# A change to a kernel

A Trainium2 kernel in raw Bass. Each change is traced through the code before it is run; then its result is given, and at the end why.

## The inputs

From the reference program:

~~~python
kernel_name = 'mk_flamingo_gated_d1_seqx_r4_f62d6f'
~~~

The reference program's inputs, by name, type and shape:

~~~text
x: float32 [16, 100, 512]
ctx_2048: float32 [16, 361, 512]
mask_BxS2_bf1: bool [16, 361]
g_xattn: float32 [1]
g_ffn: float32 [1]
L0_xattn_Wq: float32 [512, 512]
L0_xattn_Wk: float32 [512, 128]
L0_xattn_Wv: float32 [512, 128]
L0_xattn_Wo: float32 [512, 512]
L0_ffn_w_gate: float32 [2048, 512]
L0_ffn_w_up: float32 [2048, 512]
L0_ffn_w_down: float32 [512, 2048]
L0_ffn_ln_weight: float32 [2048]
~~~

## The kernel

This version passes the check below. Parts that the changes do not touch are left out, as marked.

~~~python
from contextlib import ExitStack
import concourse.bass as bass
from concourse import mybir
F32 = mybir.dt.float32
F32R = mybir.dt.float32r
BF16 = mybir.dt.bfloat16
U8 = mybir.dt.uint8
U16 = mybir.dt.uint16
ALU = mybir.AluOpType
ACT = mybir.ActivationFunctionType
AX_X = mybir.AxisListType.X
P = 128
B, SQ, D = 16, 100, 512
SK = 361
SKP = SK + 1
CT_BUFS = 3
G, HPG, DH = 4, 4, 32
H = G * HPG
HQ = HPG * SQ
C = D // P
CTW = C * SK + 1
F = 2048
FC = F // P
NJ = F // 512
T = B * SQ
NT, TAIL = T // P, T % P
KT = 121
KT_AT = [0, 120, 240]
KT_USED = [120, 120, 121]
UNITS = len(KT_AT) * G
PAIRS = H // 2
ROWS_S = 3 * DH + 5
# ... lines 33 to 36 left out
QN = WCH * F // QCH
MASKED = float(2 ** 100)
ROUND = float(1.5 * 2 ** 23)
# ... lines 40 to 43 left out
SCORES_AT = {8 + i: (i // 4, 2 * (i % 4)) for i in range(8)}
QK_STEPS = {5: 0, 9: 1, 13: 2}
SLOTS = 4
LATE_SLOT = 3
STEPS = B + 2
# ... lines 49 to 54 stand in the diff
          3: [("t", 2, 11), ("pv", 2, 1)],
          4: [("t", 1, 0)],
          5: [("t", 1, 1), ("t", 1, 2), ("pv", 2, 2)],
          6: [("t", 1, 3)],
          7: []}
def flamingo_block(nc, x, ctx_t, mask, gates, wq, wk, wv, wo, w_ffn, ln_w, alibi_q, alibi_k, eye, out):
# ... lines 61 to 73 left out
    def over(start, *specs):
        got = []
        for name, shape, dt in specs:
            got.append(at(start, name, shape, dt))
            start += size(shape, dt)
        return got, start
# ... lines 80 to 86 left out
    o_t = new("o_t", [P, HPG, T], F32)
# ... lines 88 to 118 left out
    (xl0, xl1, xt0), e = over(r_v, ("xl0", [P, C, HQ], F32R), ("xl1", [P, C, HQ], F32R), ("xt0", [SQ, XG, D], F32))
    assert e <= r_c
    (xh0, xt1), r_x = over(r_p, ("xh0", [P, C, HQ], F32R), ("xt1", [SQ, XG, D], F32))
# ... lines 122 to 124 left out
    nm_q = new("nm_q", [SQ, 2 * H], F32R)
    nm_t = new("nm_t", [2 * H, SQ], F32R)
    row_max = [new(f"row_max{i}", [SQ, H], F32) for i in range(2)]
    inv_sum = new("inv_sum", [P, HQ], F32)
    sum_kept = new("sum_kept", [P, HQ], F32)
# ... lines 130 to 132 left out
    (aq_f,), e = over(r_x, ("aq_f", [ROWS, G, HQ], F32))
    (mask_u, mask_r), e = over(e, ("mask_u", [B, SK], U8), ("mask_r", [B, SK], F32R))
    assert e <= end_all
    (ak_f,), e = over(r_i, ("ak_f", [ROWS, G, SKP], F32))
    assert e <= r_a
    (wo_f, wo_h, wo_l), e = over(
        r_wo, ("wo_f", [P, HPG, D], F32), ("wo_h", [P, HPG, D], F32R), ("wo_l", [P, HPG, D], F32R))
    assert e <= r_i
    (oh, ol), e = over(r_wo, ("oh", [P, HPG, P], F32R), ("ol", [P, HPG, P], F32R))
    (lnw,), e = over(r_i, ("lnw", [P, F], F32))
    assert e <= r_a
    (xb0, xb1, x1_0, x1_1, xd, xq_f, xq, act0, act1, ident_b), e = over(
        r_v, ("xb0", [P, D], F32), ("xb1", [P, D], F32), ("x1_0", [P, D], F32), ("x1_1", [P, D], F32),
# ... lines 146 to 155 stand in the diff
    def cols(n):
        used[0] += n
        assert used[0] <= small.shape[1]
        return small[:, used[0] - n:used[0]]
    gate_in, gate_t = cols(2), cols(2)
    minus_half, minus_round = cols(1), cols(1)
    round_mid, minus_mid = cols(1), cols(1)
    round_up = cols(1)
# ... lines 164 to 172 left out
    f_ssq, f_zmax = cols(2), cols(2)
    f_cc, f_var, f_r, f_f, f_zm, f_ym, f_yi = (cols(1) for _ in range(7))
    f_half = cols(2)
    f_qs, f_dq = [cols(1), cols(1)], [cols(1), cols(1)]
# ... lines 177 to 182 left out
    with ctx:
        def psum(name, shape):
            return ctx.enter_context(nc.psum_tensor(name, shape, F32))
        def sem(name):
            return ctx.enter_context(nc.semaphore(name))
        bank = [psum(f"bank{i}", [P, 512]) for i in range(4)]
        wide = [psum(f"wide{i}", [P, 2, 512]) for i in range(2)]
# ... lines 190 to 223 left out
        s_done, s_maxed = sem("s_done"), sem("s_maxed")
        nm_split, nm_turned, nm_ready, nm_in = sem("nm_split"), sem("nm_turned"), sem("nm_ready"), sem("nm_in")
        st_done, exp_done = sem("st_done"), sem("exp_done")
        pv_done, o_ready = sem("pv_done"), sem("o_ready")
        log_ready, inv_ready, newton_step = sem("log_ready"), sem("inv_ready"), sem("newton_step")
        o_copied = sem("o_copied")
# ... lines 230 to 235 stand in the diff
        xd_ready, scale_step, scales_ready, c_ready = sem("xd_ready"), sem("scale_step"), sem("scales_ready"), sem("c_ready")
        ident_set = sem("ident_set")
        xq_rounded, xq_turned, xq_ready = sem("xq_rounded"), sem("xq_turned"), sem("xq_ready")
        gu_done, silu_done, h_done = sem("gu_done"), sem("silu_done"), sem("h_done")
        sq_done, z_done, zmax_done = sem("sq_done"), sem("z_done"), sem("zmax_done")
        rms_step, rms_sum_set, rms_var_set, rms_set = sem("rms_step"), sem("rms_sum_set"), sem("rms_var_set"), sem("rms_set")
        qs_ready, dq_ready = sem("qs_ready"), sem("dq_ready")
        x1_kept = sem("x1_kept")
        y_rounded = sem("y_rounded")
        y_whole = [sem(f"y_whole{n}") for n in range(2)]
        y_turned = [sem(f"y_turned{n}") for n in range(2)]
        down_done, out_ready = sem("down_done"), sem("out_ready")
        out_stored = [sem(f"out_stored{i}") for i in range(2)]
        def pairs_loop(eng, first, count, step):
            with eng.Fori(0, count // 2) as i:
                for j in range(2):
                    step(i * 2 + (first + j), (first + j) % 2, i + (first + j) // 2)
# ... lines 253 to 258 left out
        def ffn_steps(eng, step):
            for t in range(3):
                step(t, t % 2, t // 2)
# ... lines 262 to 266 left out
        def _(sp):
# ... lines 268 to 332 left out
            def attention_step(b):
# ... lines 334 to 337 left out
                elif b > 2:
                    store_max(b - 1)
                if 2 <= b < B - 2:
                    sp.wait_ge(st_done, (b - 1) * UNITS)
# ... lines 342 to 344 left out
            def load_xb(t, par, rows=P):
                if not (isinstance(t, int) and t < 2):
                    sp.wait_ge(x1_ready, t - 1)
# ... lines 348 to 356 left out
            sp.dma_start(lnw[:, :], ln_w.rearrange("(a n) -> a n", a=1).broadcast_to([P, F])).then_inc(lnw_in, 16)
            def store_out(t, par, rows=P):
                sp.wait_ge(out_ready, t + 1)
                sp.dma_start(out_rows[bass.ds(t * P, rows)], ob[par][0:rows, :]).then_inc(out_stored[par], 16)
# ... lines 361 to 375 stand in the diff
                    load_xb(t + 2, t % 2, P if t + 2 < NT else TAIL)
                if t == 1:
                    sp.wait_ge(pv_done, B * 3)
# ... lines 379 to 385 stand in the diff
        @block.gpsimd
        def _(pool):
            def passed():
                pool.sem_inc(pool_passed, 1)
            def x_rstd(s, par, turn):
                pool.wait_ge(mv_done, (s + 1) * XG)
                passed()
                nc.gpsimd.tensor_scalar(var_eps[par][0:SQ, :], mv[par][0:SQ, 1:2 * XG:2], LN_EPS, None, ALU.add).then_inc(var_set, 1)
                pool.wait_ge(var_set, s + 1)
                nc.gpsimd.tensor_tensor(rstd[par][0:SQ, :], var_eps[par][0:SQ, :],
                                        minus_half[0:SQ, :].broadcast_to([SQ, XG]), ALU.pow).then_inc(rstd_set, 1)
# ... lines 397 to 409 left out
            def quantise(n):
                buf = quant_in[n % 2][:, :]
                pool.wait_ge(quant_loaded[n % 2], (n // 2 + 1) * 16)
                nc.gpsimd.tensor_scalar(buf, buf, w_scale[:, n // 8:n // 8 + 1], ROUND, ALU.mult, ALU.add).then_inc(quant_step, 1)
                pool.wait_ge(quant_step, n * 2 + 1)
                nc.gpsimd.tensor_scalar(buf, buf, ROUND + 1.0, ROUND - 1.0, ALU.min, ALU.max).then_inc(quant_step, 1)
# ... lines 416 to 428 left out
            def ln_rstd(t, rows=P):
                pool.wait_ge(ln_step, t * 2 + 2)
                passed()
                nc.gpsimd.tensor_scalar(f_ve[0:rows], f_mv[0:rows, 1:2], LN_EPS, None, ALU.add).then_inc(f_rstd_set, 1)
                pool.wait_ge(f_rstd_set, t * 2 + 1)
                nc.gpsimd.tensor_tensor(f_rstd[0:rows], f_ve[0:rows], minus_half[0:rows], ALU.pow).then_inc(f_rstd_set, 1)
# ... lines 435 to 440 left out
            def weigh(t, par, blocks, rows=P):
                for j in blocks:
                    if j == 0 and not (isinstance(t, int) and t < 2):
                        pool.wait_ge(y_whole[0], t - 1)
                        pool.wait_ge(y_whole[1], t - 1)
                    pool.wait_ge(h_done, t * NJ + (j + 1))
                    c = slice(512 * j, 512 * j + 512)
                    nc.gpsimd.tensor_tensor(z[par][0:rows, c], h[0:rows, c], lnw[0:rows, c], ALU.mult).then_inc(z_done, 1)
            def y_first(t, par, rows=P):
                pool.wait_ge(y_rounded, t * 2 + 1)
                if not (isinstance(t, int) and t == 0):
                    pool.wait_ge(y_turned[0], t * 16)
                passed()
                nc.gpsimd.tensor_scalar(y_int[0:rows, 0:F // 2], z[par][0:rows, 0:F // 2], -ROUND, 1.0, ALU.add, ALU.mult).then_inc(y_whole[0], 1)
            def rms(t, rows=P):
                pool.wait_ge(rms_sum_set, t + 1)
                passed()
                nc.gpsimd.tensor_scalar(f_var[0:rows], f_cc[0:rows], RMS_EPS, None, ALU.add).then_inc(rms_var_set, 1)
                pool.wait_ge(rms_var_set, t + 1)
                nc.gpsimd.tensor_tensor(f_r[0:rows], f_var[0:rows], minus_half[0:rows], ALU.pow).then_inc(rms_set, 1)
            def keep_x1(t, par, turn, rows=P):
                pool.wait_ge(x1_ready, t + 1)
                if not (isinstance(t, int) and t < 2):
                    pool.wait_ge(out_stored[par], turn * 16)
                passed()
                nc.gpsimd.tensor_copy(ob[par][0:rows, :], x1[par][0:rows, :]).then_inc(x1_kept, 1)
            def ffn_step(t, par, turn, rows=P, ahead=P, ahead2=P):
                weigh(t, par, (0,), rows)
# ... lines 469 to 475 stand in the diff
                weigh(t, par, (2, 3), rows)
                rms(t, rows)
                keep_x1(t, par, turn, rows)
# ... lines 479 to 499 stand in the diff
                return nc.scalar.activation(dst, src, ACT.Identity, scale=scale)
            def x_high(s):
                for c in range(C):
                    act.wait_ge(xt_done, s * C + (c + 1))
                    if c == 0 and s > 1:
                        act.wait_ge(q_done, (s - 1) * HPG)
                    copy_high(xh[s % 2][:, c, :], bank[c][:, 0:HQ]).then_inc(xh_ready, 1)
# ... lines 507 to 513 left out
            def sum_abs(n):
                buf = abs_buffer(n)
                act.wait_ge(abs_loaded[buf], 16 * abs_count(n))
                nc.scalar.activation(abs_bufs[buf][:, :], abs_bufs[buf][:, :], ACT.Abs,
                                     accum_out=w_abs[:, n:n + 1]).then_inc(abs_done, 1)
            def q_high(s, heads):
                for h in heads:
                    act.wait_ge(q_done, s * HPG + (h + 1))
                    if h == 0 and s > 1:
                        act.wait_ge(q_stored[s % 2], 16 * XG * (s // 2))
                    copy_high(qhl[s % 2][:, :, 0, h * SQ:(h + 1) * SQ], bank4[h][:, 0:HQ].rearrange("p (b q) -> p b q", b=XG),
                              scale=float(DH) ** -0.5).then_inc(qh_ready, 1)
# ... lines 526 to 553 left out
            def ctx_step(b):
# ... lines 555 to 559 left out
                copy_high(v_all[:, b, :], bank[2 + b % 2][0:KT, 0:3 * P]).then_inc(v_ready, 1)
                act.wait_ge(k_done, b + 1)
                copy_high(k_all[:, b, 0, :], bank[b % 2][:, 0:SKP]).then_inc(kh_ready, 1)
# ... lines 563 to 566 left out
            def exps(b, *units):
                for j in units:
                    act.wait_ge(st_done, b * UNITS + (j + 1))
                    if j % G == 0 and b > 0:
                        act.wait_ge(pv_done, b * 3 - (2 - j // G))
                    nc.scalar.activation(p_t[:, j, :], bank[j % 2][0:KT, 0:HQ], ACT.Exp).then_inc(exp_done, 1)
            def turned_max(b):
# ... lines 574 to 576 left out
                copy_high(nm_t[:, :], wide[1][0:2 * H, 0, 400:400 + SQ]).then_inc(nm_ready, 1)
            def keep_pv(b):
                act.wait_ge(pv_done, b * 3 + 3)
                if b > 0:
                    act.wait_ge(newton_step, b * 2 - 1)
                nc.scalar.activation(sum_kept[:, :], bank[3][:, 0:HQ], ACT.Identity).then_inc(o_copied, 1)
                nc.scalar.activation(o_t[:, :, b * SQ:(b + 1) * SQ], bank[2][:, 0:HQ].rearrange("p (h q) -> p h q", h=HPG),
                                     ACT.Identity).then_inc(o_copied, 1)
            def log_sums(b):
                act.wait_ge(o_copied, b * 2 + 1)
                if not (isinstance(b, int) and b == 0):
                    act.wait_ge(o_ready, b)
                nc.scalar.activation(log_sum[:, :], sum_kept[:, :], ACT.Ln).then_inc(log_ready, 1)
            def inverse_sums(b):
# ... lines 591 to 598 stand in the diff
                    op = copy_high(oh[:, :, r:r + rows], o_t[:, :, bass.ds(t * P, rows)])
                op.then_inc(oh_ready, 1)
            def xq_round(t, rows=P):
                act.wait_ge(scales_ready, t + 1)
                if not (isinstance(t, int) and t == 0):
                    act.wait_ge(xq_turned, t)
                nc.scalar.activation(xq_f[0:rows, :], xd[0:rows, :], ACT.Identity, bias=round_mid[0:rows],
                                     scale=f_s[0:rows]).then_inc(xq_rounded, 1)
            def xq_out(t, rows=P):
                act.wait_ge(xq_turned, t + 1)
                turned = (wide[1][:, 0, :] if isinstance(t, int) and t == 0 else bank[2][:, :]).bitcast(U16)
                nc.scalar.activation(xq[:, :, 0:rows], turned[:, 0:C * P].rearrange("p (c n) -> p c n", c=C)[:, :, 0:rows],
                                     ACT.Identity, bias=minus_mid).then_inc(xq_ready, 1)
            def attention_step(b):
                if b >= 2:
                    exps(b - 2, 4, 5)
                if b >= 3:
                    log_sums(b - 3)
                    inverse_sums(b - 3)
                if 2 <= b <= B:
                    turned_max(b - 1)
                if b == B + 1:
# ... lines 621 to 633 stand in the diff
            for b in range(B):
                ctx_step(b)
                if b == 12:
                    turned_max(0)
            for b in range(1, STEPS):
                attention_step(b)
                if b == 9:
                    act.wait_ge(wo_in, 16)
                    copy_high(wo_h[:, :, :], wo_f[:, :, :]).then_inc(wo_high, 1)
# ... lines 643 to 650 stand in the diff
                act.wait_ge(gu_done, t * NJ + (j + 1))
                if not (isinstance(t, int) and t == 0 and j < 2):
                    act.wait_ge(h_done, t * NJ + (j - 1))
                nc.scalar.activation(silu_g[j % 2][0:rows, :], wide[j % 2][0:rows, 0, :], ACT.Silu,
                                     scale=f_cg[par][0:rows]).then_inc(silu_done, 1)
            def square(t, n, rows):
                act.wait_ge(h_done, t * NJ + 2 * (n + 1))
                if not (isinstance(t, int) and t == 0 and n == 0):
                    act.wait_ge(sq_done, t * 2 + n)
                if n == 0 and not (isinstance(t, int) and t == 0):
                    act.wait_ge(rms_sum_set, t)
                nc.scalar.activation(sq_junk[0:rows, :], h[0:rows, F // 2 * n:F // 2 * (n + 1)], ACT.Square,
                                     accum_out=f_ssq[0:rows, n:n + 1]).then_inc(sq_done, 1)
            def y_round(t, par, n, rows=P):
                if n == 0:
                    act.wait_ge(qs_ready, t + 1)
                half = z[par][0:rows, F // 2 * n:F // 2 * (n + 1)]
                nc.scalar.activation(half, half, ACT.Identity, bias=round_up[0:rows],
                                     scale=f_qs[par][0:rows]).then_inc(y_rounded, 1)
            def y_second(t, par, rows=P):
                act.wait_ge(y_rounded, t * 2 + 2)
                if not (isinstance(t, int) and t == 0):
# ... lines 673 to 679 stand in the diff
                silu(t, par, 0, rows)
# ... lines 681 to 686 stand in the diff
                square(t, 0, rows)
                if ahead2:
                    o_high(t + 2, ahead2)
                silu(t, par, 2, rows)
                silu(t, par, 3, rows)
                if ahead:
# ... lines 693 to 713 stand in the diff
            nc.vector.memset(minus_round, -ROUND)
            nc.vector.memset(round_mid, ROUND + MIDDLE)
            nc.vector.memset(round_up, ROUND)
# ... lines 717 to 722 left out
            def stats_x(s, par):
                if s > 0:
                    dve.wait_ge(x_in[par], 16 * ((s + 1) // 2))
                for k in range(XG):
                    if s == 0:
                        dve.wait_ge(x_first[k], 16)
                    nc.vector.bn_stats(bn6[par][0:SQ, 6 * k:6 * k + 6], xt[par][:, k, :]).then_inc(bn_done, 1)
                for k in range(XG):
                    dve.wait_ge(bn_done, XG * s + k + 1)
                    nc.vector.bn_aggr(mv[par][0:SQ, 2 * k:2 * k + 2], bn6[par][0:SQ, 6 * k:6 * k + 6]).then_inc(mv_done, 1)
            def norm_x(s, par):
                dve.wait_ge(rstd_set, s + 1)
                for k in range(XG):
                    nc.vector.tensor_scalar(xt[par][:, k, :], xt[par][:, k, :], mv[par][0:SQ, 2 * k:2 * k + 1],
                                            rstd[par][0:SQ, k:k + 1], ALU.subtract, ALU.mult).then_inc(xn_ready, 1)
            def x_low(s):
                for c in range(C):
                    dve.wait_ge(xh_ready, s * C + c + 1)
                    nc.vector.tensor_tensor(xl[s % 2][:, c, :], bank[c][:, 0:HQ], xh[s % 2][:, c, :].bitcast(F32), ALU.subtract).then_inc(xl_ready, 1)
# ... lines 742 to 796 left out
            def largest_scores(b, u):
                dve.wait_ge(s_done, b * PAIRS + (u + 1))
                nc.vector.tensor_reduce(row_max[b % 2][:, 2 * u:2 * u + 2], wide[u % 2][0:SQ, :, 0:SK], AX_X, ALU.max).then_inc(s_maxed, 1)
            def split_max(b):
                dve.wait_ge(s_maxed, b * PAIRS + PAIRS)
                if b > 0:
                    dve.wait_ge(nm_turned, b)
                nc.vector.tensor_scalar(nm_q[:, 0:H], row_max[b % 2][:, :], -1.0, None, ALU.mult).then_inc(nm_split, 1)
                dve.wait_ge(nm_split, b * 2 + 1)
                nc.vector.scalar_tensor_tensor(out=nm_q[:, H:2 * H], in0=row_max[b % 2][:, :], scalar=-1.0,
                                               in1=nm_q[:, 0:H].bitcast(F32), op0=ALU.mult, op1=ALU.subtract).then_inc(nm_split, 1)
            def normalise(b, step):
                if step == 0:
                    dve.wait_ge(inv_ready, b + 1)
                    nc.vector.tensor_tensor(log_sum[:, :], sum_kept[:, :], inv_sum[:, :], ALU.mult).then_inc(newton_step, 1)
                elif step == 1:
                    dve.wait_ge(newton_step, b * 2 + 1)
                    nc.vector.scalar_tensor_tensor(out=log_sum[:, :], in0=log_sum[:, :], scalar=2.0, in1=inv_sum[:, :],
                                                   op0=ALU.subtract, op1=ALU.mult).then_inc(newton_step, 1)
                else:
                    dve.wait_ge(newton_step, b * 2 + 2)
                    o = o_t[:, :, bass.ds(b * SQ, SQ)]
                    nc.vector.scalar_tensor_tensor(out=o, in0=o, scalar=-1.0, in1=log_sum[:, :].rearrange("p (h q) -> p h q", h=HPG),
                                                   op0=ALU.mult, op1=ALU.mult).then_inc(o_ready, 1)
            for b in range(B):
# ... lines 822 to 824 left out
                if b in SCORES_AT:
                    old, first = SCORES_AT[b]
                    for u in range(first, first + 2):
# ... lines 828 to 833 stand in the diff
            for b in range(2, B):
                for u in range(PAIRS):
                    largest_scores(b, u)
                    if b >= 3:
                        for step in NORMALISE_BEHIND.get(u, ()):
                            normalise(b - 3, step)
# ... lines 840 to 843 left out
            def residual(t, par, turn, rows=P):
                r = slice(0, rows)
                dve.wait_ge(wo_done, t + 1)
# ... lines 847 to 853 stand in the diff
                dve.wait_ge(x1_ready, t + 1)
                nc.vector.bn_stats(f_bn[0:rows], x1[par][0:rows, :]).then_inc(ln_step, 1)
            def x1_mean_var(t, rows=P):
                dve.wait_ge(ln_step, t * 2 + 1)
                dve.sem_inc(dve_passed, 1)
                nc.vector.bn_aggr(f_mv[0:rows], f_bn[0:rows]).then_inc(ln_step, 1)
            def center(t, par, rows=P):
                r = slice(0, rows)
                dve.wait_ge(ln_step, t * 2 + 2)
                if not (isinstance(t, int) and t == 0):
                    dve.wait_ge(xq_rounded, t)
                nc.vector.tensor_scalar(xd[r, :], x1[par][r, :], f_mv[r, 0:1], None, ALU.subtract).then_inc(xd_ready, 1)
            def xd_largest(t, rows=P):
                r = slice(0, rows)
                dve.wait_ge(xd_ready, t + 1)
                nc.vector.tensor_reduce(f_am[r], xd[r, :], AX_X, ALU.max, apply_absolute_value=True).then_inc(scale_step, 1)
            def xq_scales(t, par, rows=P):
                r = slice(0, rows)
                dve.wait_ge(f_rstd_set, t * 2 + 2)
                dve.wait_ge(scale_step, t * 3 + 1)
                nc.vector.tensor_scalar(f_amc[r], f_am[r], f_rstd[r], Q_EPS, ALU.mult, ALU.max).then_inc(scale_step, 1)
                dve.wait_ge(scale_step, t * 3 + 2)
                nc.vector.reciprocal(f_inv[r], f_amc[r]).then_inc(scale_step, 1)
                nc.vector.tensor_scalar(f_cg[par][r], f_amc[r], w_g[r], None, ALU.mult).then_inc(c_ready, 1)
                dve.wait_ge(scale_step, t * 3 + 3)
                nc.vector.tensor_scalar(f_s[r], f_inv[r], f_rstd[r], 127.0, ALU.mult, ALU.mult).then_inc(scales_ready, 1)
            def h_factors(t, par, rows=P):
                r = slice(0, rows)
                nc.vector.tensor_scalar(f_c[par][r], f_amc[r], w_u[r], None, ALU.mult).then_inc(c_ready, 1)
                dve.wait_ge(c_ready, t * 3 + 2)
                nc.vector.tensor_scalar(f_c2[par][r], f_c[par][r], f_c[par][r], 1.0 / F, ALU.mult, ALU.mult).then_inc(c_ready, 1)
# ... lines 885 to 891 left out
            def largest(t, par, n, rows=P):
                r = slice(0, rows)
                dve.wait_ge(z_done, t * NJ + 2 * (n + 1))
                nc.vector.tensor_reduce(f_zmax[r, n:n + 1], z[par][r, F // 2 * n:F // 2 * (n + 1)], AX_X, ALU.max,
                                        apply_absolute_value=True).then_inc(zmax_done, 1)
            def mean_square(t, par, rows=P):
                r = slice(0, rows)
                dve.wait_ge(sq_done, t * 2 + 2)
                dve.wait_ge(c_ready, t * 3 + 3)
                nc.vector.tensor_scalar(f_cc[r], f_ssq[r, 0:1], f_ssq[r, 1:2], f_c2[par][r], ALU.add, ALU.mult).then_inc(rms_sum_set, 1)
            def whole_largest(t, rows=P):
                r = slice(0, rows)
                dve.wait_ge(zmax_done, t * 2 + 2)
                nc.vector.tensor_reduce(f_zm[r], f_zmax[r], AX_X, ALU.max).then_inc(rms_step, 1)
            def h_scales(t, par, rows=P):
                r = slice(0, rows)
                n = t * 4
                dve.wait_ge(rms_set, t + 1)
                nc.vector.tensor_scalar(f_f[r], f_r[r], f_c[par][r], None, ALU.mult).then_inc(rms_step, 1)
                dve.wait_ge(rms_step, n + 2)
                nc.vector.tensor_scalar(f_ym[r], f_zm[r], f_f[r], Q_EPS, ALU.mult, ALU.max).then_inc(rms_step, 1)
                dve.wait_ge(rms_step, n + 3)
                nc.vector.reciprocal(f_yi[r], f_ym[r]).then_inc(rms_step, 1)
                nc.vector.tensor_scalar(f_dq[par][r], f_ym[r], w_dg[r], None, ALU.mult).then_inc(dq_ready, 1)
                dve.wait_ge(rms_step, n + 4)
                nc.vector.tensor_scalar(f_qs[par][r], f_yi[r], f_f[r], 127.0, ALU.mult, ALU.mult).then_inc(qs_ready, 1)
            def second_sublayer(t, par, rows=P):
                r = slice(0, rows)
                dve.wait_ge(down_done, t + 1)
                dve.wait_ge(x1_kept, t + 1)
# ... lines 922 to 941 stand in the diff
                whole_largest(t, rows)
                h_scales(t, par, rows)
                if not (isinstance(t, int) and t == 0):
                    second_sublayer(t - 1, 1 - par)
            residual(0, 0, 0)
            x1_stats(0, 0)
            nc.vector.tensor_copy(ident_b[:, :], ident[:, :]).then_inc(ident_set, 1)
            x1_mean_var(0)
            center(0, 0)
# ... lines 951 to 973 stand in the diff
        def _(pe):
            def three_pass(dst, pairs):
                last = len(pairs) * 3 - 1
                n = 0
                for (ah, al), (bh, bl) in pairs:
                    for a, b in ((ah, bh), (al, bh), (ah, bl)):
                        mm = nc.tensor.matmul(dst, a, b, start=(n == 0), stop=(n == last))
                        n += 1
                return mm
            def turn_x(s):
                for c in range(C):
                    for k in range(XG):
# ... lines 986 to 989 left out
                        mm = nc.tensor.transpose(bank[c][:, k * SQ:(k + 1) * SQ], xt[s % 2][:, k, c * P:(c + 1) * P], ident[0:SQ, 0:SQ])
                    mm.then_inc(xt_done, 1)
            def project_q(s, heads):
# ... lines 993 to 995 left out
                for h in heads:
                    if s > 0:
                        pe.wait_ge(ql_ready, HPG * (s - 1) + h + 1)
                    cs = slice(h * P, (h + 1) * P)
# ... lines 1000 to 1008 left out
            def ctx_step(b):
# ... lines 1010 to 1013 left out
                for kt, k0 in enumerate(KT_AT):
                    for c in range(C):
                        mm = nc.tensor.matmul(bank[2 + b % 2][0:KT, kt * P:(kt + 1) * P], tile[:, c * SK + k0:c * SK + k0 + KT],
# ... lines 1017 to 1028 left out
            def scores(b, u):
# ... lines 1030 to 1037 left out
                for k in range(2):
                    g, h = divmod(2 * u + k, HPG)
                    mm = nc.tensor.matmul(wide[u % 2][0:SQ, k, 0:SKP], qs[b % SLOTS][0:ROWS_S, g, h * SQ:(h + 1) * SQ],
# ... lines 1041 to 1053 left out
            def values_and_sums(b, kt):
# ... lines 1055 to 1061 left out
                for g in range(G):
                    mm = nc.tensor.matmul(bank[3][32 * g:32 * g + 32, 0:HQ], ones_keys[0:n, :], p_t[0:n, kt * G + g, :],
# ... lines 1064 to 1068 left out
            def behind(b, u):
                for kind, old, n in BEHIND[u]:
# ... lines 1071 to 1074 left out
                    elif kind == "pv":
# ... lines 1076 to 1080 left out
            for b in range(B):
# ... lines 1082 to 1084 left out
                if b in SCORES_AT:
                    new, first = SCORES_AT[b]
                    for u in range(first, first + 2):
                        scores(new, u)
            for u in range(PAIRS):
                if u > 0:
                    behind(1, u)
            weight_totals()
            for b in range(2, B):
                for u in range(PAIRS):
                    scores(b, u)
                    behind(b, u)
            def attention_out(t, rows=P):
                pe.wait_ge(ol_ready, t + 1)
# ... lines 1099 to 1107 stand in the diff
                pe.wait_ge(xq_rounded, t + 1)
                dst = (wide[1][:, 0, :] if isinstance(t, int) and t == 0 else bank[2][:, :]).bitcast(BF16)
                if isinstance(t, int) and t == 0:
# ... lines 1111 to 1113 left out
                for c in range(C):
                    mm = nc.tensor.transpose(dst[:, c * P:c * P + rows], low[0:rows, 2 * c * P:2 * (c + 1) * P:2], ident_b[0:rows, 0:rows])
                mm.then_inc(xq_turned, 1)
            def gate_up(t, blocks, rows=P):
                for j in blocks:
                    if j == 0:
                        pe.wait_ge(xq_ready, t + 1)
                    if not (isinstance(t, int) and t == 0 and j < 2):
                        pe.wait_ge(h_done, t * NJ + (j - 1))
                    for m in range(2):
                        for c in range(C):
                            mm = nc.tensor.matmul(wide[j % 2][0:rows, m, :], xq[:, c, 0:rows],
                                                  w_q[:, m * C + c, 512 * j:512 * j + 512], start=(c == 0), stop=(c == C - 1))
                    mm.then_inc(gu_done, 1)
            def down(t, n, rows=P):
                if n == 0 and not (isinstance(t, int) and t == 0):
                    pe.wait_ge(out_ready, t)
                pe.wait_ge(y_turned[n], t * 16 + 16)
                for k in range(8 * n, 8 * n + 8):
                    mm = nc.tensor.matmul(bank[1][0:rows, :], yq[:, k, 0:rows], w_q[:, 2 * C + k // 4, (k % 4) * D:(k % 4 + 1) * D],
                                          start=(k == 0), stop=(k == FC - 1))
                if n == 1:
                    mm.then_inc(down_done, 1)
            def ffn_step(t, par, turn, rows=P, ahead=P, ahead2=P):
# ... lines 1138 to 1146 stand in the diff
                if behind:
                    down(t - 1, 0)
                if ahead:
                    turn_xq(t + 1, ahead)
                if behind:
                    down(t - 1, 1)
            behind(B, 0)
            attention_out(0)
            for u in range(1, PAIRS):
                behind(B, u)
            pe.wait_ge(quant_done, QN)
            scores_t(B - 1, 4)
            scores_t(B - 1, 5)
            values_and_sums(B - 1, 0)
# ... lines 1161 to 1172 stand in the diff
                if j == 0:
                    pe.wait_ge(xq_ready, NT + 1)
                pe.wait_ge(h_done, NT * NJ + (j - 1))
                for m in range(2):
                    for c in range(C):
                        for i in range(2):
                            f0 = 512 * (j + 2 * i)
                            mm = nc.tensor.matmul(wide[j][64 * i:64 * i + 64, m, :], xq[:, c, 64 * i:64 * i + 64],
                                                  w_q[:, m * C + c, f0:f0 + 512], start=(c == 0), stop=(c == C - 1),
# ... lines 1182 to 1199 stand in the diff
            ffn_steps(pe, ffn_step)
            gate_up_halves(0)
            gate_up_halves(1)
            swap_halves()
            down(NT - 1, 0)
            down(NT - 1, 1)
            down_halves()
def _constants():
# ... lines 1208 to 1211 left out
    m = np.repeat(slopes[:, None], SQ, 1)
    mq = (m * np.arange(SQ, dtype=np.float32)[None, :]).astype(np.float32)
# ... lines 1214 to 1218 left out
    return rows_q.reshape(5, G, HQ), rows_k.reshape(7, G, SKP), np.eye(P, dtype=np.float32)
# ... lines 1220 to 1249 left out
~~~

## The check

Each version is built for the chip and then run in the instruction-level simulator with its race detector on. The run must end, and the outputs must be finite and agree with the reference within bounds. A version can fail by a data race, a semaphore race, a deadlock, NaN or inf, wrong values, a read of memory that it has not written, or a refusal by the build. The simulator fills memory that was never written with NaN and refuses most reads of bytes that still belong to an earlier tile. The race detector takes semaphore waits and drains, with what follows from them, as order. Queue order serves between TensorE's matmuls and transposes, except in the row-tile case below; on another engine it does not order a compute instruction's write after an earlier compute instruction's read, whatever the distance. It also counts as data races, when nothing orders them, two engines on one PSUM bank and 32-partition quadrant, reads included; two matmuls from different row tiles of one tiling mode into one bank and quadrant; and two Pool instructions in which different Q7 cores both read or both write the same 16 partitions, the cores being counted from each operand's start partition. A wait on an engine's compute instruction covers its earlier compute instructions. Most reads of SBUF or PSUM bytes last written under another tensor's name are refused, padding included.

## Change 1, to the kernel above

~~~diff
--- before.py
+++ after.py
@@ -49,6 +49,7 @@
 STORED_K = 2 * SKP * 4
 QUANT_BYTES = QCH * 2
 NORMALISE_BEHIND = {3: (0, 1), 5: (2,)}
+O_TILES = (2, 3, 4, B)
 BEHIND = {0: [("t", 2, 4), ("t", 2, 5), ("pv", 2, 0), ("turn", 1, 0), ("t", 2, 6), ("t", 2, 7)],
           1: [("t", 2, 8)],
           2: [("t", 2, 9), ("t", 2, 10)],
@@ -146,10 +147,10 @@
         ("xd", [P, D], F32), ("xq_f", [P, D], F32), ("xq", [P, C, P], BF16), ("act0", [P, 512], F32),
         ("act1", [P, 512], F32), ("ident_b", [P, P], BF16))
     assert e <= r_c
-    (h, z0, z1, yq, ob0, ob1, sq_junk, y_int, lnw_halves), e = over(
+    (h, z0, z1, yq, ob0, ob1, sq_junk, y_int, lnw_halves, yq_halves), e = over(
         r_a, ("h", [P, F], F32), ("z0", [P, F], F32), ("z1", [P, F], F32), ("yq", [P, FC, P], BF16),
         ("ob0", [P, D], F32), ("ob1", [P, D], F32), ("sq_junk", [P, F // 2], F32),
-        ("y_int", [P, F], BF16), ("lnw_halves", [P, F // 2], F32))
+        ("y_int", [P, F], BF16), ("lnw_halves", [P, F // 2], F32), ("yq_halves", [P, 8, P], BF16))
     assert e <= end_all
     xb, x1, silu_g, z, ob = [xb0, xb1], [x1_0, x1_1], [act0, act1], [z0, z1], [ob0, ob1]
     used = [0]
@@ -230,6 +231,8 @@
         lnw_in = sem("lnw_in")
         halves_in = sem("halves_in")
         half_sums, halves_swapped = sem("half_sums"), sem("halves_swapped")
+        first_rounded, second_rounded = sem("first_rounded"), sem("second_rounded")
+        halves_whole, halves_turned = sem("halves_whole"), sem("halves_turned")
         xb_in = [sem(f"xb_in{i}") for i in range(2)]
         oh_ready, ol_ready, wo_done = sem("oh_ready"), sem("ol_ready"), sem("wo_done")
         x1_ready, ln_step, f_rstd_set = sem("x1_ready"), sem("ln_step"), sem("f_rstd_set")
@@ -361,15 +364,17 @@
             def turn_y(t, rows=P):
                 if not (isinstance(t, int) and t == 0):
                     sp.wait_ge(down_done, t)
-                k = 8 if rows == P else 4
                 for n in range(2):
                     sp.wait_ge(y_whole[n], t + 1)
-                    sp.dma_start_transpose(yq[:, k * n:k * n + k, :],
-                                           y_int[:, P * k * n:P * k * (n + 1)]).then_inc(y_turned[n], 16)
+                    sp.dma_start_transpose(yq[:, 8 * n:8 * n + 8, 0:rows],
+                                           y_int[0:rows, F // 2 * n:F // 2 * (n + 1)]).then_inc(y_turned[n], 16)
             def ffn_step(t, par, turn):
                 load_xb(t + 2, par)
                 turn_y(t)
                 store_out(t, par)
+            def turn_y_halves():
+                sp.wait_ge(halves_whole, 2)
+                sp.dma_start_transpose(yq_halves[:, :, :], y_int[:, 0:F // 2]).then_inc(halves_turned, 16)
             for t in range(NT + 1):
                 rows = P if t < NT else TAIL
                 if t + 2 <= NT:
@@ -379,7 +384,10 @@
                     for i in range(2):
                         sp.dma_start(lnw_halves[64 * i:64 * i + 64, :],
                                      ln_w.rearrange("(a n) -> a n", a=2)[i:i + 1].broadcast_to([64, F // 2])).then_inc(halves_in, 16)
-                turn_y(t, rows)
+                if t < NT:
+                    turn_y(t)
+                if t == NT - 1:
+                    turn_y_halves()
                 store_out(t, t % 2, rows)
             sp.wait_ge(out_stored[0], 16 * 7)
             sp.wait_ge(out_stored[1], 16 * 6)
@@ -469,7 +477,7 @@
                 if not (isinstance(t, int) and t == 0):
                     y_first(t - 1, 1 - par)
                 weigh(t, par, (1,), rows)
-                if ahead:
+                if ahead and not (isinstance(t, int) and t == 0):
                     ln_rstd(t + 1, ahead)
                 if ahead2:
                     o_low(t + 2, ahead2)
@@ -479,21 +487,16 @@
             o_low(0)
             ln_rstd(0)
             o_low(1)
+            ln_rstd(1)
             pool.wait_ge(lnw_in, 16)
-            def weigh_halves(j):
-                pool.wait_ge(h_done, NT * NJ + (j + 1))
-                c = slice(512 * j, 512 * j + 512)
-                nc.gpsimd.tensor_tensor(z[0][:, c], h[:, c], lnw_halves[:, c], ALU.mult).then_inc(z_done, 1)
             ffn_steps(pool, ffn_step)
-            pool.wait_ge(halves_in, 32)
-            weigh_halves(0)
             y_first(NT - 1, 1)
-            weigh_halves(1)
             rms(NT)
             keep_x1(NT, 0, 6, TAIL)
-            pool.wait_ge(y_rounded, NT * 2 + 1)
+            pool.wait_ge(first_rounded, 1)
             pool.wait_ge(y_turned[0], NT * 16)
-            nc.gpsimd.tensor_scalar(y_int[:, 0:512], z[0][:, 0:512], -ROUND, 1.0, ALU.add, ALU.mult).then_inc(y_whole[0], 1)
+            passed()
+            nc.gpsimd.tensor_scalar(y_int[:, 0:512], z[0][:, 0:512], -ROUND, 1.0, ALU.add, ALU.mult).then_inc(halves_whole, 1)
         @block.scalar
         def _(act):
             def copy_high(dst, src, scale=1.0):
@@ -591,8 +594,8 @@
                 act.wait_ge(log_ready, b + 1)
                 nc.scalar.activation(inv_sum[:, :], log_sum[:, :], ACT.Exp, scale=-1.0).then_inc(inv_ready, 1)
             def o_high(t, rows=P):
-                if isinstance(t, int) and t < 2:
-                    act.wait_ge(o_ready, 2 if t == 0 else B)
+                if isinstance(t, int) and t < 4:
+                    act.wait_ge(o_ready, O_TILES[t])
                 if not (isinstance(t, int) and t == 0):
                     act.wait_ge(wo_done, t)
                 for r in range(0, P, rows):
@@ -621,13 +624,15 @@
                     xq_round(0)
                 if b >= 2:
                     exps(b - 2, 6, 7)
+                if b == B:
+                    o_high(1)
                 if b == B + 1:
                     xq_out(0)
                 if b >= 2:
                     exps(b - 2, 8, 9, 10, 11)
                 if b <= B:
                     exps(b - 1, 0, 1, 2)
-                if b >= 2:
+                if 2 <= b <= B:
                     keep_pv(b - 2)
                 if b <= B:
                     exps(b - 1, 3)
@@ -643,8 +648,6 @@
                 if b == B - 2:
                     act.wait_ge(wo_low, 1)
                     o_high(0)
-            log_sums(B - 1)
-            inverse_sums(B - 1)
             def silu(t, par, j, rows=P):
                 if j == 0:
                     act.wait_ge(c_ready, t * 3 + 1)
@@ -673,7 +676,6 @@
                     act.wait_ge(y_turned[1], t * 16)
                 nc.scalar.activation(y_int[0:rows, F // 2:F], z[par][0:rows, F // 2:F], ACT.Identity,
                                      bias=minus_round[0:rows]).then_inc(y_whole[1], 1)
-            o_high(1)
             nc.scalar.preload_act_table_set("silu_and_others")
             def ffn_step(t, par, turn, rows=P, ahead=P, ahead2=P):
                 behind = not (isinstance(t, int) and t == 0)
@@ -681,6 +683,8 @@
                 if behind:
                     y_round(t - 1, 1 - par, 0)
                 silu(t, par, 1, rows)
+                if not behind:
+                    keep_pv(B - 1)
                 if behind:
                     y_round(t - 1, 1 - par, 1)
                     y_second(t - 1, 1 - par)
@@ -693,21 +697,23 @@
                     xq_round(t + 1, ahead)
                     xq_out(t + 1, ahead)
                 square(t, 1, rows)
+            def square_halves(j):
+                act.wait_ge(h_done, NT * NJ + (j + 1))
+                if j == 0:
+                    act.wait_ge(sq_done, NT * 2)
+                    act.wait_ge(rms_sum_set, NT)
+                c = slice(512 * j, 512 * j + 512)
+                nc.scalar.activation(sq_junk[:, c], h[:, c], ACT.Square, accum_out=f_ssq[:, j:j + 1]).then_inc(half_sums, 1)
             ffn_steps(act, ffn_step)
             silu(NT, 0, 0)
             y_round(NT - 1, 1, 0)
             silu(NT, 0, 1)
+            square_halves(0)
+            square_halves(1)
             y_round(NT - 1, 1, 1)
             y_second(NT - 1, 1)
-            act.wait_ge(h_done, NT * NJ + 2)
-            nc.scalar.activation(sq_junk[:, :], h[:, 0:F // 2], ACT.Square, accum_out=f_half[:, 0:1]).then_inc(half_sums, 1)
             act.wait_ge(qs_ready, NT + 1)
-            for n in range(2):
-                c = slice(512 * n, 512 * n + 512)
-                nc.scalar.activation(z[0][:, c], z[0][:, c], ACT.Identity, bias=round_up, scale=f_qs[0]).then_inc(y_rounded, 1)
-            act.wait_ge(y_rounded, NT * 2 + 2)
-            act.wait_ge(y_turned[1], NT * 16)
-            nc.scalar.activation(y_int[:, 512:1024], z[0][:, 512:1024], ACT.Identity, bias=minus_round).then_inc(y_whole[1], 1)
+            nc.scalar.activation(z[0][:, 0:512], z[0][:, 0:512], ACT.Identity, bias=round_up, scale=f_qs[0]).then_inc(first_rounded, 1)
         @block.vector
         def _(dve):
             nc.vector.memset(minus_half, -0.5)
@@ -828,6 +834,12 @@
                         largest_scores(old, u)
                 if b == 11:
                     split_max(0)
+            def normalise_last():
+                dve.wait_ge(o_copied, B * 2)
+                nc.vector.reciprocal(inv_sum[:, :], sum_kept[:, :]).then_inc(newton_step, 1)
+                dve.wait_ge(newton_step, B * 2 - 1)
+                o = o_t[:, :, (B - 1) * SQ:B * SQ]
+                nc.vector.tensor_tensor(o, o, inv_sum[:, :].rearrange("p (h q) -> p h q", h=HPG), ALU.mult).then_inc(o_ready, 1)
             split_max(1)
             weight_sums()
             weight_scales()
@@ -847,7 +859,7 @@
                 dve.wait_ge(xb_in[par], turn * 16 + (32 if isinstance(t, int) and t == NT else 16))
                 if not (isinstance(t, int) and t < 2):
                     dve.wait_ge(x1_kept, t - 1)
-                product = wide[0][:, 0, :] if isinstance(t, int) and t == 0 else bank[0][:, :]
+                product = wide[t][:, t, :] if isinstance(t, int) and t < 2 else bank[0][:, :]
                 nc.vector.scalar_tensor_tensor(out=x1[par][r, :], in0=product[r, :], scalar=gate_t[r, 0:1], in1=xb[par][r, :],
                                                op0=ALU.mult, op1=ALU.add).then_inc(x1_ready, 1)
             def x1_stats(t, par, rows=P):
@@ -922,20 +934,23 @@
                 nc.vector.scalar_tensor_tensor(out=ob[par][r, :], in0=bank[1][r, :], scalar=f_dq[par][r], in1=ob[par][r, :],
                                                op0=ALU.mult, op1=ALU.add).then_inc(out_ready, 1)
             def ffn_step(t, par, turn, rows=P, ahead=P, ahead2=P):
+                first = isinstance(t, int) and t == 0
                 by_up(t, 0, rows)
                 by_up(t, 1, rows)
-                if ahead:
+                if first:
+                    normalise_last()
+                if ahead and not first:
                     residual(t + 1, 1 - par, (t + 1) // 2 if isinstance(t, int) else turn + par, ahead)
                     x1_stats(t + 1, 1 - par, ahead)
                     x1_mean_var(t + 1, ahead)
                     center(t + 1, 1 - par, ahead)
                     xd_largest(t + 1, ahead)
                 by_up(t, 2, rows)
-                if ahead:
+                if ahead and not first:
                     xq_scales(t + 1, 1 - par, ahead)
                 largest(t, par, 0, rows)
                 by_up(t, 3, rows)
-                if ahead:
+                if ahead and not first:
                     h_factors(t + 1, 1 - par, ahead)
                 mean_square(t, par, rows)
                 largest(t, par, 1, rows)
@@ -951,23 +966,50 @@
             xd_largest(0)
             xq_scales(0, 0)
             h_factors(0, 0)
-            for b in range(B - 3, B):
-                for step in range(3):
-                    normalise(b, step)
+            for step in range(3):
+                normalise(B - 3, step)
+            residual(1, 1, 0)
+            x1_stats(1, 1)
+            x1_mean_var(1)
+            for step in range(3):
+                normalise(B - 2, step)
+            center(1, 1)
+            xd_largest(1)
+            xq_scales(1, 1)
+            h_factors(1, 1)
+            def weigh_halves(j):
+                dve.wait_ge(h_done, NT * NJ + (j + 1))
+                if j == 0:
+                    dve.wait_ge(halves_in, 32)
+                    dve.wait_ge(y_whole[0], NT - 1)
+                    dve.wait_ge(y_whole[1], NT - 1)
+                c = slice(512 * j, 512 * j + 512)
+                nc.vector.tensor_tensor(z[0][:, c], h[:, c], lnw_halves[:, c], ALU.mult).then_inc(z_done, 1)
             def halves_joined():
                 dve.wait_ge(z_done, NT * NJ + 2)
                 nc.vector.tensor_reduce(f_half[:, 1:2], z[0][:, 0:F // 2], AX_X, ALU.max, apply_absolute_value=True).then_inc(half_sums, 1)
+                dve.wait_ge(half_sums, 3)
+                nc.vector.tensor_tensor(f_half[:, 0:1], f_ssq[:, 0:1], f_ssq[:, 1:2], ALU.add).then_inc(half_sums, 1)
                 dve.wait_ge(halves_swapped, 1)
-                dve.wait_ge(half_sums, 2)
                 nc.vector.tensor_tensor(f_ssq[:, 0:1], f_half[:, 0:1], bank[3][:, 0:1], ALU.add).then_inc(half_sums, 1)
                 nc.vector.tensor_tensor(f_zm, f_half[:, 1:2], bank[3][:, 1:2], ALU.max).then_inc(rms_step, 1)
-                dve.wait_ge(half_sums, 3)
+                dve.wait_ge(half_sums, 5)
                 nc.vector.tensor_scalar(f_cc, f_ssq[:, 0:1], f_c2[0], None, ALU.mult).then_inc(rms_sum_set, 1)
+            def round_halves():
+                c = slice(512, 1024)
+                dve.wait_ge(qs_ready, NT + 1)
+                nc.vector.tensor_scalar(z[0][:, c], z[0][:, c], f_qs[0], ROUND, ALU.mult, ALU.add).then_inc(second_rounded, 1)
+                dve.wait_ge(second_rounded, 1)
+                dve.wait_ge(y_turned[0], NT * 16)
+                nc.vector.tensor_scalar(y_int[:, c], z[0][:, c], -ROUND, 1.0, ALU.add, ALU.mult).then_inc(halves_whole, 1)
             ffn_steps(dve, ffn_step)
             by_up(NT, 0)
+            weigh_halves(0)
             by_up(NT, 1)
+            weigh_halves(1)
             halves_joined()
             h_scales(NT, 0)
+            round_halves()
             second_sublayer(NT - 1, 1)
             second_sublayer(NT, 0, TAIL)
         @block.tensor
@@ -1099,9 +1141,11 @@
                 if isinstance(t, int) and t == 0:
                     pe.wait_ge(wo_low, 1)
                     pe.wait_ge(s_maxed, B * PAIRS)
+                elif isinstance(t, int) and t == 1:
+                    pe.wait_ge(s_maxed, B * PAIRS)
                 else:
                     pe.wait_ge(x1_ready, t)
-                dst = wide[0][:, 0, :] if isinstance(t, int) and t == 0 else bank[0][:, :]
+                dst = wide[t][:, t, :] if isinstance(t, int) and t < 2 else bank[0][:, :]
                 three_pass(dst[0:rows, :], [((oh[:, h, 0:rows], ol[:, h, 0:rows]), (wo_h[:, h, :], wo_l[:, h, :]))
                                                 for h in range(HPG)]).then_inc(wo_done, 1)
             def turn_xq(t, rows=P):
@@ -1138,9 +1182,7 @@
                 behind = not (isinstance(t, int) and t == 0)
                 if behind:
                     gate_up(t, (0, 1), rows)
-                else:
-                    pe.wait_ge(exp_done, B * UNITS)
-                if ahead:
+                if ahead and behind:
                     attention_out(t + 1, ahead)
                 gate_up(t, (2,), rows)
                 gate_up(t, (3,), rows)
@@ -1161,12 +1203,14 @@
             scores_t(B - 1, 6)
             scores_t(B - 1, 7)
             turn_xq(0)
+            attention_out(1)
             scores_t(B - 1, 8)
             scores_t(B - 1, 9)
             values_and_sums(B - 1, 1)
             gate_up(0, (0,))
             scores_t(B - 1, 10)
             scores_t(B - 1, 11)
+            pe.wait_ge(x1_ready, 2)
             gate_up(0, (1,))
             values_and_sums(B - 1, 2)
             def gate_up_halves(j):
@@ -1182,18 +1226,18 @@
                                                   tile_position=(0, 64 * i))
                 mm.then_inc(gu_done, 1)
             def swap_halves():
-                pe.wait_ge(half_sums, 2)
+                pe.wait_ge(half_sums, 4)
                 for i in range(2):
                     mm = nc.tensor.matmul(bank[3][64 * i:64 * i + 64, 0:2], ident[:, 64 - 64 * i:128 - 64 * i], f_half[:, 0:2],
                                           start=True, stop=True, tile_position=(0, 64 * i))
                 mm.then_inc(halves_swapped, 1)
             def down_halves():
                 pe.wait_ge(out_ready, NT)
+                pe.wait_ge(halves_turned, 16)
                 for k in range(8):
-                    pe.wait_ge(y_turned[k // 4], NT * 16 + 16)
                     for i in range(2):
                         f = 8 * i + k
-                        mm = nc.tensor.matmul(bank[1][0:TAIL, :], yq[:, k, 64 * i:64 * i + 64],
+                        mm = nc.tensor.matmul(bank[1][0:TAIL, :], yq_halves[:, k, 64 * i:64 * i + 64],
                                               w_q[:, 2 * C + f // 4, (f % 4) * D:(f % 4 + 1) * D],
                                               start=(k + i == 0), stop=(k + i == 8))
                 mm.then_inc(down_done, 1)
~~~

### Trace

1. Hunks in order.
- `O_TILES`: new `o_ready` thresholds.
- `yq_halves`: bf16 [128, 8, 128], 2048 bytes, after `lnw_halves`.
- Four semaphores added: `first_rounded`, `second_rounded`, `halves_whole`, `halves_turned`.
- SP: `turn_y` only for t < 12; `turn_y_halves` before `store_out(11)`.
- Pool: `ln_rstd(1)` hoisted; tail weighing removed; the last y cast counts on `halves_whole`.
- ACT: `o_high(1)` in step 16; `keep_pv(15)` moved into `ffn_step(0)`; log/exp of batch 15 dropped; `square_halves`; one rounding of z0[0:512].
- DVE: `normalise_last`; tile 1's residual and scales hoisted; `weigh_halves`, `round_halves`; new `half_sums` counts.
- PE: `attention_out(1)` into `wide[1][:, 1, :]`, hoisted; the `exp_done` wait removed; `x1_ready` 2 added; swap waits 4; `down_halves` reads `yq_halves`.

2. Do the thresholds cover the rows? Tile 0 holds rows 0-127 (batches 0, 1): 2. Tile 1 rows 128-255 (batches 1, 2): 3. Tile 2 rows 256-383 (batches 2, 3): 4. Tile 3 waits 16, and later tiles follow it on ACT. All are sufficient.

3. Can ACT hang at `o_high(1)` in step 16? It needs `wo_done` 1. PE issues `attention_out(0)` after `behind(16, 0)`, whose last unit is (14, 7). ACT has already done exps(14, 4..7) and `turned_max(15)`. `exps(14, 8)` needs a score that PE issues only after `attention_out(0)`, so ACT gives up nothing by waiting. `oh` is free by the same `wo_done` wait.

4. `attention_out(1)` follows `turn_xq(0)` and needs `ol_ready` 2. Pool runs `o_low(0)`, `ln_rstd(0)`, `o_low(1)`; `ln_rstd(0)` needs only tile 0's statistics. Then `ln_rstd(1)` waits `ln_step` 4, given by DVE after `residual(1)`, which needs `wo_done` 2. No cycle.

5. Bank conflict? `wide[1][:, 1, :]` is a different 2 KiB bank from `wide[1][:, 0, :]`, which `xq_out(0)` reads. The old readers of the score bank are covered by `s_maxed` 128. `gate_up(0, (1,))` overwrites both banks: `pe.wait_ge(x1_ready, 2)` covers DVE's read, and `xq_ready` 1 in block 0 covers ACT's.

6. DVE hoist: `normalise(13)` needs `inv_ready` 14 (ACT step 16). ACT's `log_sums(14)` in step 17 waits `o_ready` 14, which this gives. `normalise(14)` then gets `inv_ready` 15. `center(1)` waits `xq_rounded` 1, which ACT issues in step 17 before anything that needs tile 1. `f_amc` rewritten after `h_factors(0)` read it: `dve.wait_ge(c_ready, t * 3 + 2)` covers that read. `f_inv` was read for `f_s`; `xq_rounded` 1 implies `scales_ready` 1. `f_rstd` rewritten by Pool after `ln_step` 4, an instruction later on DVE than both readers.

7. Batch 15: `keep_pv(15)` waits `pv_done` 48 and `newton_step` 29. Total after `normalise(14)` is 30, reached before DVE's first `by_up`. The ACT read of `sum_kept` in `log_sums(14)` is closed by `log_ready` 15. DVE's `by_up(0, 0)` and `by_up(0, 1)` need silu 0 and 1, both ahead of `keep_pv` on ACT. `normalise_last` waits `o_copied` 32 = 16·2, its reciprocal makes `newton_step` 31, and it waits 31. The previous reader of `inv_sum` was waited for at 30. `o_ready` reaches 16 for `o_high(3)`. The plain reciprocal carries no sign trick, so the positive multiply is right.

8. Does late `keep_pv(15)` leave bank 2 or 3 exposed? `turn_xq(1)` writes bank 2 only after `xq_rounded` 2, issued on ACT after `keep_pv`. Bank 3 is next written by `swap_halves`. The removed `exp_done` wait guarded bank 0 for `attention_out(1)`, which no longer writes it; `attention_out(2)` follows `turn_xq(1)`, whose `xq_rounded` 2 is later on ACT than all exps.

9. A further lost order: `by_up(0, 0)` and `by_up(0, 1)` used to follow batch 15's final normalisation, hence `pv_done` 48. Now they may write `h[:, 0:1024]`, and Pool `z0[:, 0:1024]`, while `values_and_sums(15, 2)` reads `p_t` and `v_all`. Scores are all finished, because silu follows `exps(15, 11)` on ACT. Whether the start of `r_a` overlaps `p_t` depends on the layout lines, which are left out. `sq_junk`, `y_int` and `ob` are written after `keep_pv` or later. This remains the open risk.

10. Tail, squares: `square_halves(0)` waits `h_done` 49, `sq_done` 24, `rms_sum_set` 12, so `sq_junk` and `f_ssq` are free. `half_sums`: two from ACT, one from DVE's reduce; the wait of 3 needs all. The add makes 4, PE waits 4. After `halves_swapped` the sum makes 5, and `f_cc` waits 5. `f_ssq[:, 0:1]` is rewritten after PE's chain from the add that read it.

11. Weighing: z0's last readers are tile 10's casts; `y_whole` 11 on both covers them. `z_done` was waited at 48 by `largest(11, 1)` before DVE adds 49 and 50, so its two incrementing engines are ordered. `rms_step` goes 48, 49 (`f_zm`), 50 (`f_f`), matching `n + 2` with n = 48.

12. Rounding: ACT takes z0[0:512] and Pool casts it after `first_rounded` 1; DVE takes 512:1024. Both casts wait `y_turned[0]` 192, so the transpose of tile 11's `y_int[:, 0:1024]` has landed. In SBUF, `tensor_scalar` with a [P, 1] scalar and an immediate is legal on DVE. `halves_whole` 2 needs both engines.

13. Does SP block in `turn_y_halves` before `store_out(11)`? Pool's `keep_x1(12, 0, 6)` needs `out_stored[0]` 96, which is tile 10. DVE's `round_halves` precedes `second_sublayer(11)` but needs only `turn_y(11)`'s first half, fed by `y_first(11)` ahead of `rms(12)` on Pool. It completes.

14. Values: column k·128 of half i is feature block 8i + k, as `f = 8 * i + k`. `stop=(k + i == 8)` is true only at k = 7, i = 1. `halves_turned` 16 guards every read of `yq_halves`. Two transposes share the SP stream; per the Trainium skill's DMA page, corruption needs two different streams. Its write-side bytes are old attention space, dead by tile 11.

15. Space: 2048 more bytes before `assert e <= end_all`; `end_all` is not printed, so no total can be formed.

16. Weighing: no printed line fails. The riskiest new access is the `wide[1][:, 1, :]` product, closed by `pe.wait_ge(x1_ready, 2)`; the remaining doubt is the early `h` and `z0` writes of step 9, a possible race if the hidden layout overlaps. The forecast is a pass.

Verdict before the run: it passes the check (chance of passing: 73 in 100).

### Result

The version passed the check. It also gave the right result on a Trainium2 chip.

## Why change 1 passed

A near version failed with a semaphore race:

~~~text
SemaphoreRace: Pool (I-1095) waits for semaphore $182 halves_rounded >= 1, which can be met by DVE (I-3561) (incremented it to 1) and also by Activation (I-2312) (incremented it to 2): on hardware the wait may pass after either.
~~~

From that version to this one:

~~~diff
--- before.py
+++ after.py
@@ -232,5 +232,6 @@
         halves_in = sem("halves_in")
         half_sums, halves_swapped = sem("half_sums"), sem("halves_swapped")
-        halves_rounded, halves_whole, halves_turned = sem("halves_rounded"), sem("halves_whole"), sem("halves_turned")
+        first_rounded, second_rounded = sem("first_rounded"), sem("second_rounded")
+        halves_whole, halves_turned = sem("halves_whole"), sem("halves_turned")
         xb_in = [sem(f"xb_in{i}") for i in range(2)]
         oh_ready, ol_ready, wo_done = sem("oh_ready"), sem("ol_ready"), sem("wo_done")
@@ -493,5 +494,5 @@
             rms(NT)
             keep_x1(NT, 0, 6, TAIL)
-            pool.wait_ge(halves_rounded, 1)
+            pool.wait_ge(first_rounded, 1)
             pool.wait_ge(y_turned[0], NT * 16)
             passed()
@@ -713,5 +714,5 @@
             y_second(NT - 1, 1)
             act.wait_ge(qs_ready, NT + 1)
-            nc.scalar.activation(z[0][:, 0:512], z[0][:, 0:512], ACT.Identity, bias=round_up, scale=f_qs[0]).then_inc(halves_rounded, 1)
+            nc.scalar.activation(z[0][:, 0:512], z[0][:, 0:512], ACT.Identity, bias=round_up, scale=f_qs[0]).then_inc(first_rounded, 1)
         @block.vector
         def _(dve):
@@ -998,6 +999,6 @@
                 c = slice(512, 1024)
                 dve.wait_ge(qs_ready, NT + 1)
-                nc.vector.tensor_scalar(z[0][:, c], z[0][:, c], f_qs[0], ROUND, ALU.mult, ALU.add).then_inc(halves_rounded, 1)
-                dve.wait_ge(halves_rounded, 2)
+                nc.vector.tensor_scalar(z[0][:, c], z[0][:, c], f_qs[0], ROUND, ALU.mult, ALU.add).then_inc(second_rounded, 1)
+                dve.wait_ge(second_rounded, 1)
                 dve.wait_ge(y_turned[0], NT * 16)
                 nc.vector.tensor_scalar(y_int[:, c], z[0][:, c], -ROUND, 1.0, ALU.add, ALU.mult).then_inc(halves_whole, 1)
~~~

The easiest place to break is the last rounding, now split over two engines. ACT rounds `z[0][:, 0:512]` and DVE rounds `z[0][:, 512:1024]`. Both start from `qs_ready` 13, and nothing orders one before the other. Pool casts only the first half, so its wait must stand for ACT's write. `pool.wait_ge(first_rounded, 1)` does that, because only ACT increments `first_rounded`. DVE waits on its own `second_rounded`.

The near version gave both roundings one counter, `halves_rounded`. Its message says Pool's wait for 1 "can be met by DVE (I-3561)" and "also by Activation (I-2312)". If DVE came first, Pool could cast unrounded columns 0 to 511. The message names the fault: "on hardware the wait may pass after either".

`halves_whole` is still shared by Pool and DVE, but its only printed wait is for 2, the full count, so both casts are required. `half_sums` is shared as well. ACT's two squares and DVE's reduce make 3, and the fourth and fifth increments come only after waits for 3 and `halves_swapped`. The hoisted product in `wide[1][:, 1, :]` is protected by `pe.wait_ge(x1_ready, 2)` before `gate_up(0, (1,))`.

The trace in hindsight. The forecast was right. Step 12 comes closest to the deciding place: it ties Pool's cast to `first_rounded` 1 and requires both engines for `halves_whole` 2. It does not say why Pool's wait for 1 cannot sit on a counter that both roundings increment, which is what the near version's failure shows. Steps 10 and 11 check the other shared counters correctly (3, 4, 5; 48 to 50), and steps 3, 4 and 13 close the possible cycles.

Step 9 rested on the left-out layout of `r_a` and `p_t`. The pass settles that the checker found no race there, and step 15's unformed space total fits, since the build accepted it. Step 8's claim about the next write to bank 3 and step 14's about dead attention space also lean on left-out lines.

To carry over. When a stage is split over two engines, check that each wait below the full count of a shared semaphore can be met by only one set of increments. Otherwise each half whose completion is waited for alone needs its own semaphore, or the other half's increment must be ordered after that wait or after the increments it counts.
